# A change to a kernel

A Trainium2 kernel in raw Bass. Each change is traced through the code before it is run; then its result is given, and at the end why.

## The inputs

From the reference program:

~~~python
kernel_name = 'mk_flamingo_gated_d4_seqx_r8_2cd954'
~~~

The reference program's inputs, by name, type and shape:

~~~text
x: float32 [32, 64, 256]
ctx_2048: float32 [32, 64, 256]
mask_BxS2_bk0: bool [32, 64]
g_xattn: float32 [4]
g_ffn: float32 [4]
L0_ffn_gate_w: float32 [8, 256]
L0_ffn_w1: float32 [8, 256, 176]
L0_ffn_w3: float32 [8, 256, 176]
L0_ffn_w2: float32 [8, 176, 256]
L0_ffn_sw1: float32 [256, 352]
L0_ffn_sw3: float32 [256, 352]
L0_ffn_sw2: float32 [352, 256]
L1_xattn_Wq: float32 [256, 256]
L1_xattn_Wg: float32 [256, 256]
L1_xattn_bg: float32 [256]
L1_xattn_Wkv: float32 [512, 256]
L1_xattn_Wo: float32 [256, 256]
L1_ffn_router_w: float32 [8, 256]
L1_ffn_gate_w: float32 [8, 512, 256]
L1_ffn_up_w: float32 [8, 512, 256]
L1_ffn_down_w: float32 [8, 256, 512]
L2_xattn_Wq: float32 [256, 256]
L2_xattn_Wk: float32 [64, 256]
L2_xattn_Wv: float32 [64, 256]
L2_xattn_Wfc: float32 [256, 256]
L2_xattn_bfc: float32 [256]
L2_ffn_W1: float32 [7, 256, 256]
L2_ffn_Wg: float32 [7, 256, 256]
L2_ffn_W2: float32 [7, 256, 256]
L2_ffn_Ws1: float32 [256, 256]
L2_ffn_Wsg: float32 [256, 256]
L2_ffn_Ws2: float32 [256, 256]
L2_ffn_gate_w: float32 [256, 7]
L2_ffn_gate_b: float32 [7]
L2_ffn_biases: float32 [7]
L3_xattn_decay: float32 []
L3_xattn_W_in: float32 [256, 256]
L3_xattn_b_in: float32 [256]
L3_xattn_W_out: float32 [256, 256]
L3_xattn_b_out: float32 [256]
L3_xattn_gamma: float32 [256]
L3_xattn_beta: float32 [256]
L3_ffn_w1: float32 [1024, 256]
L3_ffn_w2: float32 [256, 1024]
~~~

## The kernel

This version passes the check below. Parts that the changes do not touch are left out, as marked.

~~~python
from contextlib import ExitStack
import numpy as np
import concourse.bass as bass
from concourse import mybir
ACT = mybir.ActivationFunctionType
ALU = mybir.AluOpType
AX = mybir.AxisListType
F32 = mybir.dt.float32
F32R = mybir.dt.float32r
BF16 = mybir.dt.bfloat16
F16 = mybir.dt.float16
I32 = mybir.dt.int32
# ... lines 13 to 15 left out
P = 128
D = 256
DC = D // P
BATCH, SEQ = 32, 64
TOK = BATCH * SEQ
TILES = TOK // P
# ... lines 22 to 40 left out
def build_program(nc, io):
    ctx = ExitStack()
    with ctx:
# ... lines 44 to 50 left out
        ident = sb("ident", [P, P])
# ... lines 52 to 70 left out
        work = sb("work", [P, WORK])
# ... lines 72 to 80 left out
        bank_pair = [ctx.enter_context(nc.psum_tensor(f"bank{2 * i}{2 * i + 1}", [P, 2, 512], F32)) for i in range(4)]
        bank = [bank_pair[i // 2][:, i % 2, :] for i in range(8)]
        def over(name, base, at, shape, dt=F32):
# ... lines 84 to 120 left out
        def hold(eng, s, value):
            eng.wait_ge(s, value)
            eng.sem_inc(passed, 1)
# ... lines 124 to 142 left out
        const_set, gates_set, ident_set = sem("const_set"), sem("gates_set"), sem("ident_set")
# ... lines 144 to 152 left out
        def setup_gpsimd(pool):
            pool.memset(ident[:, :], 0.0).then_inc(const_set, 1)
# ... lines 155 to 158 left out
            pool.affine_select(out=ident[:, :], in_=ident[:, :], compare_op=ALU.not_equal, fill=1.0, base=0,
                               pattern=[[-1, P]], channel_multiplier=1).then_inc(ident_set, 1)
            pool.wait_ge(ident_set, 1)
            pool.tensor_copy(identb[:, :], ident[:, :]).then_inc(ident_set, 1)
# ... lines 163 to 172 left out
        def make_norm(sublayer, parts=None, split=None, turn=0):
# ... lines 174 to 199 left out
            def vector_tile(dve, t, k, into):
                there = sublayer * TILES + (t // 2 * 2 + 2 if sublayer in (2, 4) else (t - k) + BT)
                if isinstance(t, int):
# ... lines 203 to 207 left out
            def vector_norm(dve, i, into=xn):
                for k in range(BT):
                    vector_tile(dve, i * BT + k, k, into[:, k, :])
# ... lines 211 to 216 left out
            def tensor(pe, i, tiles=xn, at=0):
                for c in range(DC):
                    for k in range(BT):
                        if c == 0:
                            pe.wait_ge(n.xn, (n.first + i) * BT + k + 1)
                        tp = pe.transpose(bank[at + c][:, k * P:(k + 1) * P], tiles[:, k, c * P:(c + 1) * P], ident[:, :])
# ... lines 223 to 232 left out
            n.vector_norm, n.vector_rest, n.tensor, n.scalar = vector_norm, vector_rest, tensor, scalar
# ... lines 234 to 287 left out
        def inside(t):
            return not isinstance(t, int) or 0 <= t < TILES
# ... lines 290 to 293 left out
        def layer0_attention(before, done):
# ... lines 295 to 308 left out
            SOFT, BARRED, CASTS_FROM = 2, 16e30, 6
            IN, SCORE, TURN, OUT = bank[0:2], bank[2:4], bank[4:6], bank[6:8]
# ... lines 311 to 331 left out
            def scalar_in(act, t, k):
                act.wait_ge(s.in_ps, t + 1)
                if not isinstance(t, int) or t >= 2:
# ... lines 335 to 356 left out
            def vector_norm(dve, t, k):
                if not isinstance(t, int) or t >= RING:
                    hold(dve, s.in_ps, t - RING + 1)
                norm.vector_tile(dve, t, k, xn[:, k, :])
            def vector(dve):
# ... lines 362 to 376 left out
                for t in range(2):
                    vector_norm(dve, t, t)
                masks()
                def step(t, k):
                    j = k % 2
                    k2 = (k + 2) % RING
                    if inside(t + 2):
                        vector_norm(dve, t + 2, k2)
# ... lines 385 to 395 left out
                    if inside(t - 2):
# ... lines 397 to 400 left out
                        dve.scalar_tensor_tensor(x_tile(t - 2), OUT[j][:, 0:D], scale[:, j:j + 1], x_tile(t - 2), ALU.mult, ALU.add).then_inc(done, 1)
# ... lines 402 to 404 left out
            def tensor_in(pe, t, k):
# ... lines 406 to 408 left out
                if not isinstance(t, int) or t >= 2:
                    hold(pe, s.inT, t - 1)
                for c in range(DC):
                    pe.transpose(IN[k % 2][:, c * P:(c + 1) * P], xn[:, k, c * P:(c + 1) * P], ident[:, :])
                for c in range(DC):
                    tp = pe.transpose(IN[k % 2][:, D + c * P:D + (c + 1) * P], context[:, t, c * P:(c + 1) * P], ident[:, :])
                tp.then_inc(s.in_ps, 1)
            def tensor(pe):
                tensor_in(pe, 0, 0)
                def step(t, k):
# ... lines 419 to 431 left out
                    if inside(t - 1):
                        hold(pe, s.exp, t)
                        pe.transpose(TURN[1 - j][:, 0:P], prob[:, 1 - j, :], ident[:, :]).then_inc(s.probT_ps, 1)
                    if inside(t - 2):
                        hold(pe, s.probT, t - 1)
                        if not inside(t):
                            hold(pe, done, t - 3)
                        pe.matmul(OUT[j][:, 0:D], probT[:, j, :], context[:, t - 2, :], start=True, stop=True).then_inc(s.out, 1)
# ... lines 440 to 444 left out
        def make_router(name, use, lay, experts, w_rows, dram_w, dram_b=None, dram_bias=None):
# ... lines 446 to 488 left out
            def tensor_weights(pe):
                if w_rows:
                    pe.wait_ge(r.loaded, loads)
                    for c in range(DC):
                        tp = pe.transpose(bank[4][:, c * E:(c + 1) * E], w_in[0:E, c * P:(c + 1) * P], ident[0:E, 0:E])
# ... lines 494 to 503 left out
            def tensor_turn(pe, i):
                hold(pe, r.logitsT, first_block + i + 1)
                for k in range(BT):
                    tp = pe.transpose(bank[5][:, k * E:(k + 1) * E], logitsT[0:E, k * P:(k + 1) * P], ident[0:E, 0:E])
                tp.then_inc(r.turned_ps, 1)
# ... lines 509 to 521 left out
        whole_sems = sems("whole", "raw size total chain ternary tern shifted w_tp w up relu once prod peak pair rate turned "
                            "wholeT down acc")
        tern_raw = sems("tern_raw", "0 1 2")
        def make_ternary():
            w = Names()
            E, I = 8, 512
# ... lines 528 to 833 left out
        PAIRS, BACK_PAIRS = TILES // 2, ((0, 1), (1, 2), (2, 4), (4, 8))
# ... lines 835 to 865 left out
        def sorted_experts(name, sublayer, split, turn, gate, before, done, g, experts, top, inner, shared_inner, router_args, at,
                           load_shared, load_routed, steps_at, beside):
            E, K, I, SI, NT = experts, top, inner, shared_inner, g.NT
# ... lines 869 to 872 left out
            NC = len(chunks)
            UNITS = BLOCKS * NC
# ... lines 875 to 919 left out
            y_back = over(name + "_back", xhi_at, 0, [P, PAIRS, K, 2, D])
# ... lines 921 to 989 left out
            def sync(sp):
# ... lines 991 to 1024 left out
                for x, (a, b) in enumerate(BACK_PAIRS):
# ... lines 1026 to 1029 left out
                    for c in range(a, b):
                        for k in range(K):
                            sp.dma_start(y_back[:, (c + PAIRS // 2) % PAIRS, k], rows[c, k]).then_inc(s.back[x], 16)
            def gpsimd(pool):
                pool.wait_ge(*before)
# ... lines 1035 to 1083 left out
            def scalar(act):
                act.wait_ge(*before)
# ... lines 1086 to 1096 left out
                for u in range(UNITS):
# ... lines 1098 to 1206 left out
            def vector(dve):
                dve.wait_ge(*before)
# ... lines 1209 to 1223 left out
                for u in range(UNITS):
# ... lines 1225 to 1256 left out
                dve.sem_inc(done, TILES)
            def combine_tile(dve, t):
                c = t // 2
                for x, (a, b) in enumerate(BACK_PAIRS):
                    if t == 2 * a:
                        dve.wait_ge(s.back[x], 16 * K * (b - a))
                for k in range(K):
                    dve.tensor_tensor(X[:, t, :], X[:, t, :], y_back[:, (c + PAIRS // 2) % PAIRS, k, t % 2, :], ALU.add).then_inc(s.acc, 1)
                    dve.wait_ge(s.acc, K * t + k + 1)
                dve.bn_stats(ln_stat[:, t, :], X[:, t, :]).then_inc(s.stat, 1)
                dve.wait_ge(s.stat, 2 * t + 1)
                dve.bn_aggr(ln_mv[:, t, :], ln_stat[:, t, :]).then_inc(s.stat, 1)
# ... lines 1269 to 1272 left out
            layer0_tail.combine_tile, layer0_tail.combined, layer0_tail.all_out = combine_tile, combined, all_out
# ... lines 1274 to 1312 left out
            def tensor_in(pe, j):
# ... lines 1314 to 1316 left out
                for c in range(DC):
                    tp = pe.transpose(bank[j % 2][:, c * P:(c + 1) * P], got[:, j % IN_RING, c * P:(c + 1) * P], ident[:, :])
                tp.then_inc(s.in_ps, 1)
            def tensor(pe):
                pe.wait_ge(*before)
# ... lines 1322 to 1331 left out
                for u in range(UNITS + 1):
                    if u < UNITS:
# ... lines 1334 to 1341 left out
                hold(pe, p.hid, UNITS)
# ... lines 1343 to 1349 left out
                for j in range(NT + 2):
# ... lines 1351 to 1363 left out
                    if 1 <= j <= NT:
# ... lines 1365 to 1368 left out
                        for c in range(DC):
                            if c == 0:
                                beside.tensor(pe, j, bank[4 + i % 2])
                            tp = pe.transpose(bank[4 + i % 2][0:KR, c * P:(c + 1) * P], act32[:, i % 2, c * KR:(c + 1) * KR], ident[:, :])
# ... lines 1373 to 1388 left out
        def layer0_experts(before, done):
# ... lines 1390 to 1431 left out
            return sorted_experts("f0", 1, 0, 0, gates[:, 4:5], before, done, sorted0, EXPERTS, 2, L0_I, SHARED, (True, io["L0_ffn_gate_w"]),
                                  at, load_shared, load_routed, steps_at, beside)
        def layer1_attention(before, done):
            HEADS = 16
# ... lines 1436 to 1438 left out
            UP_FRONT, LATER = 4, 1
# ... lines 1440 to 1456 left out
            (
                s.mask, s.ones, s.in_ps, s.inT, s.keyq_ps, s.val_ps, s.neg, s.grown, s.keyq, s.values,
                s.gate, s.sum_ps, s.sum, s.num, s.den, s.att, s.attT_ps, s.attT, s.out, s.part, s.parts
            ) = late.of("mask ones in_ps inT keyq_ps val_ps neg grown keyq values gate sum_ps sum num den att "
                     "attT_ps attT out part parts")
# ... lines 1462 to 1464 left out
            IN, KEYQ, VAL, SUM, NUM, OUT = bank[0], bank[1], bank[2], (bank[3], bank[4]), bank[5], bank[6]
# ... lines 1466 to 1487 left out
            def gpsimd(pool):
# ... lines 1489 to 1498 left out
                pool.wait_ge(*before)
                for c in range(PAIRS):
                    layer0_tail.combined(pool, 2 * c + 2)
                    if c == PAIRS - 1:
# ... lines 1503 to 1507 left out
            def scalar(act):
# ... lines 1509 to 1514 left out
                def step(t, k):
                    j = k % 2
                    if inside(t - 2):
                        act.wait_ge(s.attT_ps, t - 1)
                        act.activation(attendedT[:, j, :], OUT[:, 0:D], ACT.Copy).then_inc(s.attT, 1)
# ... lines 1520 to 1534 left out
            def vector_norm(dve, t, k):
                norm.vector_tile(dve, t, k, xn[:, k, :])
            def vector_bias(dve):
# ... lines 1538 to 1546 left out
                link(dve.tensor_scalar(bias_parts, bias_part[:, 0, :], ident[0:3, 0:1], None, ALU.mult))
                link(dve.scalar_tensor_tensor(bias_parts, bias_part[:, 1, :], ident[0:3, 1:2], bias_parts, ALU.mult, ALU.add))
                dve.scalar_tensor_tensor(bias_parts, bias_part[:, 2, :], ident[0:3, 2:3], bias_parts, ALU.mult, ALU.add).then_inc(s.parts, 1)
            def vector(dve):
                dve.wait_ge(*before)
                dve.sem_inc(norm.stat, 2 * TILES)
                dve.memset(values[:, :, :, P:AUG].rearrange("p j c h -> p (j c) h"), 1.0).then_inc(s.ones, 1)
                for t in range(UP_FRONT):
                    layer0_tail.combine_tile(dve, t)
                for t in range(2):
                    vector_norm(dve, t, t)
                vector_bias(dve)
                dve.wait_ge(s.mask, 5)
                def step(t, k):
                    j = k % 2
                    if inside(t + 2):
                        if not isinstance(t, int) or t >= 2:
                            dve.wait_ge(s.in_ps, t - 1)
                        vector_norm(dve, t + 2, (k + 2) % RING)
# ... lines 1566 to 1575 left out
                    if inside(t - 2):
                        dve.wait_ge(s.out, t - 1)
                        dve.scalar_tensor_tensor(x_tile(t - 2), OUT[:, D:2 * D], gates[:, 1:2], x_tile(t - 2), ALU.mult, ALU.add).then_inc(done, 1)
# ... lines 1579 to 1581 left out
                    if inside(t + UP_FRONT):
                        layer0_tail.combine_tile(dve, t + UP_FRONT)
                    if inside(t - 1):
# ... lines 1585 to 1593 left out
                        dve.tensor_tensor(attended[:, 1 - j, :].rearrange("p (h e) -> p h e", h=HEADS), scaled[:, 1 - j, :].rearrange("p (h e) -> p h e", h=HEADS),
                                          per_den[:, 1 - j, :].unsqueeze(2).to_broadcast([P, HEADS, HD]), ALU.mult).then_inc(s.att, 1)
# ... lines 1596 to 1598 left out
                    if inside(t - 2):
                        hold(dve, done, before[1] + t - 1)
                        next_stat(dve, t - 2)
                every_tile(dve, step)
            def tensor_in(pe, t, k):
                hold(pe, ctx_here[k], t // RING * 16 + 16 if isinstance(t, int) else (t - k) * (16 // RING) + 16)
                hold(pe, norm.xn, norm.first * BT + t + 1)
                for c in range(DC):
                    pe.transpose(IN[:, c * P:(c + 1) * P], xn[:, k, c * P:(c + 1) * P], ident[:, :])
                for c in range(DC):
                    tp = pe.transpose(IN[:, D + c * P:D + (c + 1) * P], ctx_in[:, k, c * P:(c + 1) * P], ident[:, :])
                tp.then_inc(s.in_ps, 1)
            def tensor(pe):
                pe.wait_ge(weight.loaded, was.loaded + 16 * 5)
                for j, (_, _, a0, n) in enumerate(weights):
                    for c in range(DC):
                        for a in range(n):
                            at = (c * n + a) * P
                            tp = pe.transpose(bank[j + at // 512][:, at % 512:at % 512 + P], raw_w[:, a0 + a, c * P:(c + 1) * P], ident[:, :])
                    tp.then_inc(weight.turned, 1)
                pe.wait_ge(weight.ready, was.ready + DC * len(weights))
                pe.wait_ge(*before)
# ... lines 1621 to 1624 left out
                def step(t, k):
# ... lines 1626 to 1639 left out
                    if inside(t - 2):
                        hold(pe, s.attT, t - 1)
                        for c in range(DC):
                            mm = pe.matmul(OUT[:, D:2 * D], attendedT[:, j, c * P:(c + 1) * P], wo[:, c, :], start=c == 0, stop=c == DC - 1)
# ... lines 1644 to 1673 left out
                    if inside(t - 1):
                        hold(pe, s.att, t)
                        if not isinstance(t, int) or t >= 2:
                            hold(pe, done, before[1] + t - 1)
                        for c in range(DC):
                            tp = pe.transpose(OUT[:, c * P:(c + 1) * P], attended[:, 1 - j, c * P:(c + 1) * P], ident[:, :])
                        tp.then_inc(s.attT_ps, 1)
# ... lines 1681 to 1683 left out
        def make_quant(use, lay, scratch, dst):
# ... lines 1685 to 1705 left out
            def tensor(pe, i):
# ... lines 1707 to 1709 left out
                for c in range(DC):
                    for k in range(BT):
                        tp = pe.transpose(bank[6 + c][:, k * P:(k + 1) * P], shifted[:, i % 2, k, c * P:(c + 1) * P], ident[:, :])
# ... lines 1713 to 1720 left out
        layer2_early, layer1_tail = Names(), Names()
        layer2_weights, layer2_entry = Names(), Names()
        def layer1_experts(before, done):
            E, K, I = 8, 2, 512
            IC = I // P
# ... lines 1726 to 1739 left out
            (
                s.raw, s.size, s.total, s.chain, s.gate, s.tern, s.shifted, s.w_tp, s.w, s.up, s.relu, s.once,
                s.prod, s.peak, s.pair, s.rate, s.turned, s.wholeT, s.down, s.acc1
# ... lines 1743 to 1746 left out
            PAIRS = (NT + 1) // 2
# ... lines 1748 to 1767 left out
            wholeT = over("f1_wholeT", xhi_at, 5376, [P, 2, I], BF16)
# ... lines 1769 to 1783 left out
            after.up = after.relu = after.peak = after.wholeT = after.down = after.shifted = after.turned = NT
            after.pair = after.rate = PAIRS
            after.acc = TILES
            after.chain = chain0 + 4 * ((NT + QUAD - 1) // QUAD) + PAIRS
# ... lines 1788 to 1795 left out
            def gpsimd(pool):
                pool.wait_ge(*before)
# ... lines 1798 to 1851 left out
            def scalar_back(act, j):
# ... lines 1853 to 1855 left out
                act.activation(wholeT[:, j % 2, :], bank[5 + j % 2][:, :], ACT.Copy, bias=-MAGIC).then_inc(s.wholeT, 1)
# ... lines 1857 to 1862 left out
            def scalar(act):
                act.wait_ge(*before)
# ... lines 1865 to 1956 left out
            def vector(dve):
                dve.wait_ge(*before)
# ... lines 1959 to 1980 left out
                dve.sem_inc(done, TILES)
            def combine_tile(dve, t):
                for c, (a, b) in enumerate(BACK):
                    if t == a:
                        dve.wait_ge(s.back[c % 4], 16 * K * (c // 4 + 1))
                for k in range(K):
                    dve.scalar_tensor_tensor(X[:, t, :], y_back[:, k, t % BACK_SLOTS, :], sorter.share[:, k, t:t + 1], X[:, t, :],
                                             ALU.mult, ALU.add).then_inc(s.acc[k], 1)
                    dve.wait_ge(s.acc[k], t + 1)
                dve.bn_stats(ln_stat[:, t, :], X[:, t, :]).then_inc(s.stat, 1)
                dve.wait_ge(s.stat, 2 * t + 1)
                dve.bn_aggr(ln_mv[:, t, :], ln_stat[:, t, :]).then_inc(s.stat, 1)
            def combined(eng, tiles):
                eng.wait_ge(s.stat, 2 * tiles)
            layer1_tail.combine_tile, layer1_tail.combined = combine_tile, combined
# ... lines 1996 to 2025 left out
            def tensor_turn(pe, j):
                pe.wait_ge(s.shifted, j + 1)
                if j >= 2:
                    pe.wait_ge(s.wholeT, j - 1)
                for c in range(IC):
                    tp = pe.transpose(bank[5 + j % 2][:, c * P:(c + 1) * P], shifted[:, j % 2, c * P:(c + 1) * P], ident[:, :])
                tp.then_inc(s.turned, 1)
            def tensor_down(pe, j, at):
                pe.wait_ge(s.wholeT, j + 1)
                if j:
                    pe.wait_ge(s.out, j)
                for c in range(IC):
                    mm = pe.matmul(bank[7][:, 0:D], wholeT[:, j % 2, c * P:(c + 1) * P], weights[:, ds(at + (DOWN * MAT + c * D), D)],
# ... lines 2039 to 2041 left out
            def tensor(pe):
                pe.wait_ge(*before)
# ... lines 2044 to 2079 left out
        def layer2_attention(before, done):
            HEADS, GROUPS, HD = 32, 8, 8
            GD = GROUPS * HD
            PAIRS = HEADS // GROUPS // 2
            UNITS = BATCH * PAIRS
            QB = 4
            DEVIATIONS_AT = {1: (2,), 2: (3,), 3: (4,), 4: (5,), 5: (6, 7)}
            WEIGHTS_AT = {1: (0,), 2: (1,), 3: (2,), 5: (3, 4), 6: (5,), 7: (6,)}
            UP_FRONT = 4
            PARTS = BATCH // QB
            PT = QB * SEQ // P
            SLOTS = 2 * QB
            ROUND = SLOTS * PAIRS
# ... lines 2093 to 2102 left out
            SCORES = 2 * PAIRS
            score, prob, probT = lay(SCORES, GROUPS * SEQ), lay(2, GROUPS * SEQ), lay(2, GROUPS * SEQ)
            top, inv = lay(2, GROUPS), lay(2 * PAIRS, GROUPS)
            attended, attendedT = lay(2, PAIRS * GD), lay(2, 2, SEQ)
            band, in_group, in_half = lay(2, GROUPS), lay(GROUPS), lay(HALF)
            readT = lay(2, PAIRS * P)
# ... lines 2109 to 2111 left out
            (
                s.fold, s.group, s.ones, s.bias, s.biased, s.ctx_ps, s.cT, s.x_ps, s.xT, s.kv_ps, s.kT,
                s.vblk, s.q_ps, s.qT, s.kblk, s.score, s.top, s.shifted, s.exp, s.probT_ps, s.probT, s.readT_ps, s.readT, s.read, s.inv, s.att, s.attT_ps,
                s.attT, s.out
            ) = late.of("fold group ones bias biased ctx_ps cT x_ps xT kv_ps kT vblk q_ps qT kblk score top "
                     "shifted exp probT_ps probT readT_ps readT read inv att attT_ps attT out")
# ... lines 2118 to 2123 left out
            SOFT, IN, TURN, READ, OUT = (bank_pair[0], bank_pair[2]), bank[2], bank[3], bank[6], bank[7]
            def inside(i, x, units):
                return not isinstance(i, int) or 0 <= x < units
            def over_units(eng, step, last):
                for x in range(ROUND):
                    step(0, x)
                with eng.Fori(0, UNITS // ROUND - 2) as i:
                    for x in range(ROUND, 2 * ROUND):
                        step(i, x)
                for x in range(UNITS - ROUND, UNITS + last):
                    step(0, x)
            def nth(i, x, per):
                return i * (ROUND // per) + x // per
            def soft(x):
                at = x // PAIRS % 2 * HALF * SEQ
                return SOFT[x % PAIRS][:, :, at:at + HALF * SEQ]
            PART = QB * PAIRS
            BATCH_U, TILE_U = PAIRS, 2 * PAIRS
# ... lines 2142 to 2160 left out
            def sync(sp):
                tiles = io["ctx_2048"].rearrange("b s d -> (b s) d").rearrange("(t p) d -> t p d", p=P)
                layer2_weights.sync_first(sp)
                for i in range(1, TILES // RING):
                    for k in range(RING):
                        sp.wait_ge(s.ctx_ps, (i - 1) * (RING // PT) + k // PT + 1)
# ... lines 2167 to 2170 left out
                sp.wait_ge(s.score, UNITS // TILE_U)
# ... lines 2172 to 2174 left out
            def gpsimd(pool):
# ... lines 2176 to 2188 left out
                def biased(h):
                    for e in range(PT):
                        t = h * PT + e
                        pool.wait_ge(norm.xn, norm.first * BT + t + 1)
                        pool.tensor_tensor(x_tile(t), x_tile(t), bias, ALU.add).then_inc(s.biased, 1)
                def keys(h):
                    n = [P, HALF, SEQ]
                    for b in range(QB):
                        pool.wait_ge(s.kT, h + 1)
                        if not isinstance(h, int) or h:
# ... lines 2199 to 2201 left out
                pool.wait_ge(*before)
                def deviations(h):
                    layer1_tail.combined(pool, 2 * h + 2)
# ... lines 2205 to 2222 left out
            def scalar_context(act, h, at):
                act.wait_ge(s.ctx_ps, h + 1)
                for c in range(DC):
                    got = IN[:, c * QB * SEQ:(c + 1) * QB * SEQ].rearrange("p (b t) -> p b t", b=QB)
                    act.activation(cT[:, c], got.unsqueeze(2).to_broadcast([P, QB, 2, SEQ]), ACT.Copy).then_inc(s.cT, 1)
            FIRST_TOKENS, FIRST_QUERIES = (IN, TURN), (READ, OUT)
# ... lines 2229 to 2238 left out
            def scalar_keys(act, h, at):
                act.wait_ge(s.kv_ps, h + 1)
                if not isinstance(h, int) or h:
# ... lines 2242 to 2273 left out
            def scalar(act):
                act.wait_ge(weight.loaded, was.loaded + 16 * 5)
                for a in range(DC):
                    cols = raw_f[:, a, :].rearrange("p (g q m d) -> p m q g d", g=GROUPS, q=PAIRS, m=2)
                    for m in range(2):
                        act.activation(fold_f[:, a, m, :].rearrange("p (q g d) -> p q g d", q=PAIRS, g=GROUPS), cols[:, m], ACT.Copy).then_inc(s.fold, 1)
                act.wait_ge(weight.turned, was.turned + 1)
                for c in range(DC):
                    cols = bank[0][:, c * D:(c + 1) * D].rearrange("p (g q m d) -> p m q g d", g=GROUPS, q=PAIRS, m=2)
                    for m in range(2):
                        act.activation(wqT[:, c, m, :].rearrange("p (q g d) -> p q g d", q=PAIRS, g=GROUPS), cols[:, m], ACT.Copy).then_inc(weight.ready, 1)
                act.activation(flat(wfT), bank[1][:, :], ACT.Copy).then_inc(weight.ready, 1)
                for half in range(2):
                    act.activation(wkT[:, :, half * GD:(half + 1) * GD], bank[2][:, 0:DC * GD].rearrange("p (c k) -> p c k", c=DC), ACT.Copy).then_inc(weight.ready, 1)
                act.activation(flat(wvT), bank[2][:, DC * GD:2 * DC * GD], ACT.Copy).then_inc(weight.ready, 1)
                act.wait_ge(s.ones, 3)
                for stage in (scalar_context, scalar_keys):
                    stage(act, 0, 0)
                for stage in (scalar_first_tokens, scalar_first_queries):
                    for e in range(PT):
                        stage(act, e)
                def step(i, x):
                    if inside(i, x, UNITS):
                        act.wait_ge(s.shifted, i * ROUND + x + 1)
                        act.activation(prob[:, x % 2, :], score[:, x % SCORES, :], ACT.Exp, scale=HD ** -0.5).then_inc(s.exp, 1)
# ... lines 2299 to 2308 stand in the diff
                        act.activation(readT[:, (x - 2) // 2 % 2, :], READ[:, 0:PAIRS * P], ACT.Copy).then_inc(s.readT, 1)
                    if x >= ENTRY_FROM:
                        scalar_entry(act, x)
                over_units(act, step, 10)
            def vector_norm(dve, t, k):
                norm.vector_tile(dve, t, k, xn[:, k, :])
            def vector(dve):
                dve.wait_ge(*before)
                dve.sem_inc(norm.stat, 2 * TILES)
                for t in range(UP_FRONT - 1):
                    layer1_tail.combine_tile(dve, t)
# ... lines 2320 to 2329 stand in the diff
                        dve.wait_ge(s.score, nth(i, x, TILE_U) + 1)
                        dve.tensor_reduce(top[:, x % 2, :].rearrange("p (h g) -> p h g", h=HALVES), got, AX.X, ALU.max).then_inc(s.top, 1)
                        dve.wait_ge(s.top, U + 1)
                        if not isinstance(i, int) or x >= SCORES:
# ... lines 2334 to 2341 stand in the diff
                        hold(dve, s.read, t + 1)
                        dve.reciprocal(inv, got[:, :, :, HD]).then_inc(s.inv, 1)
# ... lines 2344 to 2349 stand in the diff
                        dve.wait_ge(s.biased, t + 1)
                        dve.scalar_tensor_tensor(x_tile(t), OUT[:, 2 * P:2 * P + D], gates[:, 2:3], x_tile(t), ALU.mult, ALU.add).then_inc(done, 1)
                        hold(dve, done, before[1] + t + 1)
                        next_stat(dve, t)
                    if x >= ENTRY_FROM:
                        vector_entry(dve, x)
                for x in range(UNITS + 11):
                    step(0, x)
            def tensor_context(pe, h, at):
                if not isinstance(h, int) or h:
                    hold(pe, s.qT, h + 1)
                for e in range(PT):
                    k = at * PT + e
                    hold(pe, ctx_here[k], RING_LOADS + h * 8 - at * 8 + 16)
                for c in range(DC):
                    for e in range(PT):
                        tp = pe.transpose(IN[:, (c * PT + e) * P:(c * PT + e + 1) * P], ctx_in[:, at * PT + e, c * P:(c + 1) * P], ident[:, :])
                tp.then_inc(s.ctx_ps, 1)
            def tensor_first_tokens(pe, e):
# ... lines 2369 to 2372 left out
                for c in range(DC):
                    tp = pe.transpose(FIRST_TOKENS[e][:, c * P:(c + 1) * P], xn[:, e, c * P:(c + 1) * P], ident[:, :])
# ... lines 2375 to 2381 left out
            def tensor_tokens(pe, h, at):
                hold(pe, norm.xn, norm.first * BT + h * PT + PT)
                hold(pe, s.cT, h * DC + DC)
                for c in range(DC):
                    for e in range(PT):
                        tp = pe.transpose(IN[:, (c * PT + e) * P:(c * PT + e + 1) * P], xn[:, at * PT + e, c * P:(c + 1) * P], ident[:, :])
                tp.then_inc(s.x_ps, 1)
            def tensor_keys(pe, h, at):
                if isinstance(h, int) and h == 0:
# ... lines 2391 to 2407 left out
            def tensor_scores(pe, i, x):
                if isinstance(i, int) and x < PART:
                    hold(pe, s.qT, x // TILE_U + 1)
                elif x % PART == 0:
                    hold(pe, s.qT, nth(i, x, PART) + 2)
                hold(pe, s.kblk, nth(i, x, BATCH_U) + 2)
                if not isinstance(i, int) or x >= TILE_U:
                    hold(pe, s.shifted, i * ROUND + x)
                for b in range(2):
                    slot = (x // PAIRS + b) % SLOTS
                    for pair in range(PAIRS):
# ... lines 2419 to 2424 left out
            def tensor(pe):
                pe.wait_ge(s.fold, 2 * DC)
                for c in range(DC):
                    for a in range(DC):
                        pe.transpose(bank[0][:, c * D + a * P:c * D + (a + 1) * P], raw_q[:, a, c * P:(c + 1) * P], ident[:, :])
                for m in range(2):
                    for a in range(DC):
                        pe.transpose(bank[1][:, m * D + a * P:m * D + (a + 1) * P], fold_f[:, a, m, :], ident[:, :])
                for j, w in enumerate((raw_k, raw_v)):
                    for c in range(DC):
                        at = (j * DC + c) * GD
                        tp = pe.transpose(bank[2][:, at:at + GD], w[0:GD, c * P:(c + 1) * P], ident[0:GD, 0:GD])
                tp.then_inc(weight.turned, 1)
                pe.wait_ge(weight.ready, was.ready + 2 * DC + 4)
                for stage in (tensor_context, tensor_keys):
                    stage(pe, 0, 0)
                for e in range(PT):
                    tensor_first_tokens(pe, e)
                for e in range(PT):
                    tensor_first_queries(pe, e)
                    if e == 0:
                        tensor_scores(pe, 0, 0)
                def step(i, x):
                    if x % 2 == 0 and inside(i, x - 2, UNITS):
                        slot, B = (x - 2) // PAIRS % SLOTS, nth(i, x - 2, BATCH_U)
                        hold(pe, s.probT, i * ROUND + x)
                        if not isinstance(B, int) or B:
                            hold(pe, s.readT, B)
                        for pair in range(PAIRS):
                            for c in range(SC):
                                mm = pe.matmul(READ[c * 2 * AUG:(c + 1) * 2 * AUG, pair * P:(pair + 1) * P], vblk[:, slot, c, :],
                                               probT[:, pair, c * P:(c + 1) * P], start=True, stop=True, skip_group_check=True)
                        mm.then_inc(s.readT_ps, 1)
                    if inside(i, x, UNITS):
                        if x % 2 == 1:
                            hold(pe, s.probT, i * ROUND + x)
                        hold(pe, s.exp, i * ROUND + x + 1)
# ... lines 2462 to 2470 stand in the diff
                            for m in range(PAIRS):
# ... lines 2472 to 2490 stand in the diff
                over_units(pe, step, 10)
            return sync, gpsimd, scalar, vector, tensor
        def layer2_experts(before, done):
            E, K, I = 7, 3, 256
            IC = I // P
            NT = K * TILES + E - 1
            UP_COLS, DOWN_AT = 2 * I, DC * 2 * I
            EACH = DOWN_AT + IC * D
            UNITS = BLOCKS * IC
            RANKS_AT = 2
            STAGES, PIECES = 5, 3
            PIECE = EACH // PIECES
            GATHERS = 8
            GATE = gates[:, 6:7]
            tokens = nc.dram_tensor("f2_tokens", (TOK, D), F32, kind="Internal").ap()
            outputs = nc.dram_tensor("f2_outputs", (K * TOK + NT * P, D), F32, kind="Internal").ap()
            p, s = Names(), Names()
            (
# ... lines 2509 to 2624 left out
            def tensor_summary(pe):
                pe.wait_ge(weight.loaded, was_m.loaded + 16 * 4 + 16 * 2)
                for j, w in enumerate((raw_in, raw_out)):
                    for c in range(DC):
                        for a in range(DC):
                            tp = pe.transpose(TURNED[j][:, c * D + a * P:c * D + (a + 1) * P], w[:, a, c * P:(c + 1) * P], ident[:, :])
# ... lines 2631 to 2641 left out
                for c in range(DC):
                    tp = pe.transpose(POOLED_T[:, c * BATCH:(c + 1) * BATCH], pooled_rows[:, c * P:(c + 1) * P], ident[0:BATCH, 0:BATCH])
# ... lines 2644 to 2660 left out
            GROUPS = (slice(0, 2 * BT), slice(2 * BT, 3 * BT), slice(3 * BT, TILES))
# ... lines 2662 to 2683 left out
            def entry_tensor(pe, i, c):
# ... lines 2685 to 2688 left out
                for k in range(BT):
                    if c == 0:
                        pe.wait_ge(norm.xn, (norm.first + i) * BT + k + 1)
                    tp = pe.transpose(ENTRY[i][c][:, k * P:(k + 1) * P], through[i % 2][:, k, c * P:(c + 1) * P], ident[:, :])
# ... lines 2693 to 2727 left out
            def gpsimd(pool):
                pool.wait_ge(*before)
# ... lines 2730 to 2756 left out
            def scalar(act):
# ... lines 2758 to 2773 left out
                for u in range(UNITS):
# ... lines 2775 to 2829 left out
            def vector(dve):
# ... lines 2831 to 2878 left out
                dve.sem_inc(done, TILES)
# ... lines 2880 to 2900 left out
            def tensor_in(pe, j):
# ... lines 2902 to 2904 left out
                for c in range(DC):
                    tp = pe.transpose(bank[j % 2][:, c * P:(c + 1) * P], got[:, j % GATHERS, c * P:(c + 1) * P], ident[:, :])
                tp.then_inc(s.in_ps, 1)
            def tensor(pe):
# ... lines 2909 to 2922 left out
                for u in range(UNITS + 1):
                    if u == RANKS_AT:
                        sorter.tensor_ranks(pe)
                    if UNITS - K <= u < UNITS:
                        sorter.tensor_inverse(pe, u - (UNITS - K))
                    if u < UNITS:
# ... lines 2929 to 2939 left out
                for j in range(NT + 2):
# ... lines 2941 to 2953 left out
                    if 1 <= j <= NT:
# ... lines 2955 to 2960 left out
                        for c in range(IC):
                            tp = pe.transpose(bank[4 + i % 2][:, c * P:(c + 1) * P], act32[:, i % 2, c * P:(c + 1) * P], ident[:, :])
# ... lines 2963 to 2979 left out
        def make_whole_weights():
            w = Names()
            I = 1024
            IC = I // P
# ... lines 2984 to 3036 left out
            def tensor_turn(pe):
                for q in range(4):
                    m, half = divmod(q, 2)
                    pe.wait_ge(whole.tern, was.tern + m + 1)
                    for j in range(IC):
                        at = j * D + half * P if m == UP else (j % 2) * I + (half * IC // 2 + j // 2) * P
                        tp = pe.transpose(bank[q][:, :].bitcast(BF16)[:, j * P:(j + 1) * P], tern[:, m, at:at + P], identb[:, :])
                    tp.then_inc(whole.w_tp, 1)
# ... lines 3045 to 3053 left out
        def layer3_attention(before, done):
# ... lines 3055 to 3088 left out
            def gpsimd(pool):
# ... lines 3090 to 3097 left out
                pool.wait_ge(*before)
# ... lines 3099 to 3119 left out
            def vector(dve):
# ... lines 3121 to 3129 left out
                def outputs(i):
# ... lines 3131 to 3136 left out
                    for k in range(BT):
                        t = i * BT + k
                        dve.wait_ge(s.scaled, t + 1)
                        dve.scalar_tensor_tensor(X[:, t, :], y(t), rstd[:, t:t + 1], X[:, t, :], ALU.mult, ALU.add).then_inc(done, 1)
                    for k in range(BT):
                        dve.wait_ge(done, before[1] + i * BT + k + 1)
# ... lines 3143 to 3183 left out
        def layer3_experts(before, done):
            I = 1024
            IC = I // P
# ... lines 3187 to 3194 left out
            hidden, shifted, wholeT = lay(2, I), lay(2, I), lay(2, I, dt=BF16)
# ... lines 3196 to 3199 left out
            (
                s.raw, s.size, s.total, s.chain, s.ternary, s.tern, s.shifted, s.w_tp, s.w, s.up, s.relu, s.once,
                s.prod, s.peak, s.pair, s.rate, s.turned, s.wholeT, s.down, s.acc
# ... lines 3203 to 3227 left out
            def scalar_gelu(act, T, k):
                act.wait_ge(s.up, was.up + T + 1)
                act.wait_ge(s.shifted, was.shifted + T - 1)
                for h in range(2):
                    act.activation(hidden[:, k % 2, h * HALF:(h + 1) * HALF], bank[2 * (k % 2) + h][:, :], ACT.Gelu,
                                   scale=gelu_scale[:, ds(T, 1)]).then_inc(s.relu, 1)
            def scalar_back(act, T, k):
                act.wait_ge(s.turned, was.turned + T + 1)
                for h in range(2):
                    act.activation(wholeT[:, k % 2, h * HALF:(h + 1) * HALF], bank[4 + h][:, :], ACT.Copy, bias=-MAGIC).then_inc(s.wholeT, 1)
            def vector_peak(dve, T, k):
                j = slice(k % 2, k % 2 + 1)
                dve.wait_ge(s.relu, was.relu + T * 2 + 2)
                dve.tensor_reduce(peak[:, j], hidden[:, k % 2, :], AX.X, ALU.max, apply_absolute_value=True).then_inc(s.peak, 1)
                dve.wait_ge(s.peak, was.peak + T + 1)
                dve.tensor_scalar(unit[:, j], peak[:, j], QUANT_EPS, 1.0 / 127, ALU.max, ALU.mult).then_inc(s.pair, 1)
            def vector_shift(dve, T, k):
                j = slice(k % 2, k % 2 + 1)
                hold(dve, s.pair, was.pair + T * 2 + 1)
                dve.reciprocal(rate[:, j], unit[:, j]).then_inc(s.rate, 1)
                dve.tensor_scalar(out_scale[:, k % BT:k % BT + 1], unit[:, j], out_factor, None, ALU.mult).then_inc(s.pair, 1)
                dve.wait_ge(s.rate, was.rate + T + 1)
                hold(dve, s.turned, was.turned + T - 1)
                dve.tensor_scalar(shifted[:, k % 2, :], hidden[:, k % 2, :], rate[:, j], MAGIC, ALU.mult, ALU.add).then_inc(s.shifted, 1)
            def vector_back(dve, T, k):
                dve.wait_ge(s.down, was.down + T + 1)
                dve.wait_ge(s.pair, was.pair + T * 2 + 2)
                dve.scalar_tensor_tensor(x_tile(T), bank[6 + k % 2][:, 0:D], out_scale[:, k % BT:k % BT + 1], x_tile(T),
                                         ALU.mult, ALU.add).then_inc(s.acc, 1)
            def tensor_up(pe, T, k):
                hold(pe, s.relu, was.relu + T * 2 - 2)
                for h in range(2):
                    for c in range(DC):
                        mm = pe.matmul(bank[2 * (k % 2) + h][:, :], flat(xqT[:, c:c + 1, ds(T * P, P)]), up_w[:, c, h * HALF:(h + 1) * HALF],
                                       start=c == 0, stop=c == DC - 1)
# ... lines 3263 to 3268 stand in the diff
            def tensor_down(pe, T, k):
                hold(pe, s.wholeT, was.wholeT + T * 2 + 2)
                hold(pe, s.acc, was.acc + T - 1)
                for c in range(IC):
                    mm = pe.matmul(bank[6 + k % 2][:, 0:D], wholeT[:, k % 2, c * P:(c + 1) * P], down_w[:, c, :],
                                   start=c == 0, stop=c == IC - 1)
                mm.then_inc(s.down, 1)
            def over_blocks(eng, step):
                step(0, True)
                with eng.Fori(1, BLOCKS - 1) as i:
                    step(i, True)
                step(BLOCKS - 1, False)
            def scalar(act):
                for i in range(2):
                    scalar_norm(act, i)
                for i in range(BLOCKS):
                    if i + 2 < BLOCKS:
                        scalar_norm(act, i + 2)
# ... lines 3287 to 3291 left out
                def step(i, more):
                    for k in range(BT):
                        T = i * BT + k
                        if k + 2 < BT or more:
                            scalar_gelu(act, T + 2, k)
                        scalar_back(act, T, k)
                over_blocks(act, step)
            def vector(dve):
                dve.wait_ge(*before)
# ... lines 3301 to 3309 left out
                def step(i, more):
                    for k in range(BT):
                        T = i * BT + k
                        if k + 1 < BT or more:
                            vector_peak(dve, T + 1, k + 1)
                        if k >= 2 or not isinstance(i, int) or i:
                            vector_back(dve, T - 2, (k - 2) % BT)
                        if k + 1 < BT or more:
                            vector_shift(dve, T + 1, k + 1)
                over_blocks(dve, step)
                for k in range(BT - 2, BT):
                    vector_back(dve, TILES - BT + k, k)
                dve.wait_ge(s.acc, was.acc + TILES)
                dve.sem_inc(done, TILES)
            def tensor(pe):
                for i in range(BLOCKS):
                    quant.tensor(pe, i)
                    if i == 0:
                        pe.wait_ge(s.w, was.w + 4)
                    elif i <= 2:
                        tensor_up(pe, i - 1, i - 1)
                pe.wait_ge(quant.turned, (quant.first + BLOCKS) * DC)
                def step(i, more):
                    for k in range(BT):
# ... lines 3334 to 3342 stand in the diff
        done = sem("done")
        makers = [layer0_attention, layer0_experts, layer1_attention, layer1_experts,
                  layer2_attention, layer2_experts, layer3_attention, layer3_experts]
        sublayers = [make((done, j * TILES), done) for j, make in enumerate(makers)]
        block = ctx.enter_context(nc.Block())
        @block.sync
        def _(sp):
            setup_sync(sp)
            scan_programs[SYNC](sp)
            sublayers[0][SYNC](sp)
            clear_sync(sp, sorted0)
            for sublayer in sublayers[1:]:
                sublayer[SYNC](sp)
        @block.gpsimd
        def _(pool):
            setup_gpsimd(pool)
            scan_programs[GPSIMD](pool)
            clear_gpsimd(pool, sorted0)
# ... lines 3361 to 3401 left out
~~~

## The check

Each version is built for the chip and then run in the instruction-level simulator with its race detector on. The run must end, and the outputs must be finite and agree with the reference within bounds. A version can fail by a data race, a semaphore race, a deadlock, NaN or inf, wrong values, a read of memory that it has not written, or a refusal by the build. The simulator fills memory that was never written with NaN and refuses most reads of bytes that still belong to an earlier tile.

## Change 1, to the kernel above

~~~diff
--- before.py
+++ after.py
@@ -2299,10 +2299,14 @@
                     if inside(i, x - 1, UNITS):
                         act.wait_ge(s.probT_ps, i * ROUND + x)
                         act.activation(probT[:, (x - 1) % 2, :], TURN[:, :], ACT.Copy).then_inc(s.probT, 1)
-                    if x % 4 == 0 and inside(i, x - 8, UNITS):
-                        act.wait_ge(s.attT_ps, nth(i, x - 8, TILE_U) + 1)
+                    if x % 4 == 1 and inside(i, x - 9, UNITS):
+                        act.wait_ge(s.attT_ps, nth(i, x - 9, TILE_U) + 1)
                         act.activation(attendedT, OUT[:, 0:2 * P].rearrange("p (b m t) -> p m b t", b=2, m=2), ACT.Copy).then_inc(s.attT, 1)
-                    if 1 <= x % PART <= 4 and inside(i, x + PART, UNITS):
+                    if x == 1:
+                        scalar_context(act, 1, 1)
+                    if x % PART == 0 and x and inside(i, x + PART, UNITS):
+                        scalar_context(act, nth(i, x, PART) + 1, (x // PART + 1) % 2)
+                    if 2 <= x % PART <= 4 and inside(i, x + PART, UNITS):
                         scalar_stages[x % PART - 1](act, nth(i, x, PART) + 1, (x // PART + 1) % 2)
                     if x % 2 == 0 and inside(i, x - 2, UNITS):
                         act.wait_ge(s.readT_ps, nth(i, x - 2, BATCH_U) + 1)
@@ -2320,10 +2324,11 @@
                 for t in range(PT):
                     vector_norm(dve, t, t)
                 layer1_tail.combine_tile(dve, UP_FRONT - 1)
+                def part_norm(h):
+                    for e in range(PT):
+                        vector_norm(dve, h * PT + e, h % 2 * PT + e)
+                part_norm(1)
                 def step(i, x):
-                    if x % PART == 0 and inside(i, x + PART, UNITS):
-                        for e in range(PT):
-                            vector_norm(dve, (nth(i, x, PART) + 1) * PT + e, (x // PART + 1) % 2 * PT + e)
                     if inside(i, x, UNITS):
                         U = i * ROUND + x
                         got = soft(x).rearrange("p h (g k) -> p h g k", g=HALF)
@@ -2334,8 +2339,10 @@
                             dve.wait_ge(s.exp, U - SCORES + 1)
                         dve.tensor_tensor(score[:, x % SCORES, :].rearrange("p (h g k) -> p h g k", h=HALVES, g=HALF), got,
                                           top[:, x % 2, :].rearrange("p (h g) -> p h g", h=HALVES).unsqueeze(3).to_broadcast([P, HALVES, HALF, SEQ]), ALU.subtract).then_inc(s.shifted, 1)
-                        if x % 3 == 1 and UP_FRONT + x // 3 < TILES:
-                            layer1_tail.combine_tile(dve, UP_FRONT + x // 3)
+                        if x == 1:
+                            layer1_tail.combine_tile(dve, UP_FRONT)
+                        if x % TILE_U == TILE_U - 1 and UP_FRONT + 1 + x // TILE_U < TILES:
+                            layer1_tail.combine_tile(dve, UP_FRONT + 1 + x // TILE_U)
                     if x % 4 == 1 and inside(i, x - 9, UNITS):
                         t = nth(i, x - 9, TILE_U)
                         got = OUT[:, :].rearrange("p (m g a) -> p m g a", m=2 * PAIRS, g=GROUPS)
@@ -2344,6 +2351,8 @@
                         dve.wait_ge(s.inv, t + 1)
                         dve.tensor_tensor(attended.rearrange("p b (m g d) -> p (b m) g d", m=PAIRS, g=GROUPS), got[:, :, :, 0:HD],
                                           inv.unsqueeze(3).to_broadcast([P, 2 * PAIRS, GROUPS, HD]), ALU.mult).then_inc(s.att, 1)
+                    if x % PART == PART - 1 and x + 1 + PART < UNITS:
+                        part_norm(x // PART + 2)
                     if x % 4 == 3 and inside(i, x - 11, UNITS):
                         t = nth(i, x - 11, TILE_U)
                         dve.wait_ge(s.out, t + 1)
@@ -2462,9 +2471,9 @@
                         for c in range(SC):
                             tp = pe.transpose(TURN[:, c * P:(c + 1) * P], prob[:, x % 2, c * P:(c + 1) * P], ident[:, :])
                         tp.then_inc(s.probT_ps, 1)
-                    if x % 4 == 1 and inside(i, x - 5, UNITS):
-                        t = nth(i, x - 5, TILE_U)
-                        hold(pe, s.readT, 2 * nth(i, x - 5, TILE_U) + 2)
+                    if x % 4 == 2 and inside(i, x - 6, UNITS):
+                        t = nth(i, x - 6, TILE_U)
+                        hold(pe, s.readT, 2 * t + 2)
                         if not isinstance(t, int) or t:
                             hold(pe, done, before[1] + t)
                         for j in range(2):
@@ -2472,19 +2481,23 @@
                                 at = (j * PAIRS + m) * P
                                 tp = pe.transpose(OUT[:, at:at + P], readT[:, j, m * P:(m + 1) * P], ident[:, :])
                         tp.then_inc(s.read, 1)
-                    if x % 4 == 3 and inside(i, x - 7, UNITS):
-                        hold(pe, s.att, nth(i, x - 7, TILE_U) + 1)
+                    if x % 4 == 0 and inside(i, x - 8, UNITS):
+                        hold(pe, s.att, nth(i, x - 8, TILE_U) + 1)
                         for j in range(2):
                             tp = pe.transpose(OUT[:, j * P:(j + 1) * P], attended[:, j], ident[:, :])
                         tp.then_inc(s.attT_ps, 1)
-                    if x % 4 == 0 and inside(i, x - 8, UNITS):
-                        hold(pe, s.attT, nth(i, x - 8, TILE_U) + 1)
+                    if x % 4 == 1 and inside(i, x - 9, UNITS):
+                        hold(pe, s.attT, nth(i, x - 9, TILE_U) + 1)
                         for m in range(2):
                             mm = pe.matmul(OUT[:, 2 * P:2 * P + D], attendedT[:, m].rearrange("p b t -> p (b t)"), wfT[:, m, :], start=m == 0, stop=m == 1)
                         mm.then_inc(s.out, 1)
                     if x in ENTRY_TURNS:
                         layer2_entry.tensor(pe, *ENTRY_TURNS[x])
-                    if x % PART < 4 and inside(i, x + PART, UNITS):
+                    if x == 0:
+                        tensor_context(pe, 1, 1)
+                    if x % PART == PART - 1 and inside(i, x + 1 + PART, UNITS):
+                        tensor_context(pe, nth(i, x + 1, PART) + 1, ((x + 1) // PART + 1) % 2)
+                    if 1 <= x % PART < 4 and inside(i, x + PART, UNITS):
                         tensor_stages[x % PART](pe, nth(i, x, PART) + 1, (x // PART + 1) % 2)
                     if x % TILE_U == 1 and inside(i, x + 3, UNITS):
                         tensor_scores(pe, i, x + 3)
@@ -3263,6 +3276,7 @@
                 mm.then_inc(s.up, 1)
             def tensor_turn(pe, T, k):
                 hold(pe, s.shifted, was.shifted + T + 1)
+                hold(pe, s.wholeT, was.wholeT + T * 2)
                 for c in range(IC):
                     tp = pe.transpose(bank[4 + c // 4][:, c % 4 * P:(c % 4 + 1) * P], shifted[:, k % 2, c * P:(c + 1) * P], ident[:, :])
                 tp.then_inc(s.turned, 1)
@@ -3334,9 +3348,9 @@
                         T = i * BT + k
                         if k + 2 < BT or more:
                             tensor_up(pe, T + 2, k)
+                        tensor_turn(pe, T, k)
                         if k or not isinstance(i, int) or i:
                             tensor_down(pe, T - 1, (k - 1) % BT)
-                        tensor_turn(pe, T, k)
                 over_blocks(pe, step)
                 tensor_down(pe, TILES - 1, BT - 1)
             return sync, gpsimd, scalar, vector, tensor
~~~

### Trace

1. The diff, in order.
- Scalar: the `attendedT` copy moves from `x % 4 == 0` to `x % 4 == 1`. `scalar_context` moves to x = 1, then to `x % PART == 0`.
- Vector: `part_norm(1)` runs before the loop, and later parts run at `x % PART == PART - 1`, ahead of the residual block (xn slots, norm.xn).
- Vector: `combine_tile` goes from every third unit to x = 1 and then `x % TILE_U == 3`.
- PE: the OUT `read` transposes of `readT` move from `x % 4 == 1` to `2`. The attended transposes move from 3 to 0, and the output matmul from 0 to 1 (bank 7; read, attT_ps, out).
- PE: `tensor_context` moves to x = 0, then to `x % PART == 7` (bank 2, ctx_ps).
- Layer 3: `tensor_turn` gains a hold on `s.wholeT` and is issued before `tensor_down(T - 1)`.

2. Constants: PAIRS = 2, UNITS = 64, PT = 2, ROUND = 16, PART = 8, BATCH_U = 2, TILE_U = 4, SCORES = 4. Scalar and PE run x = 0..15, then x = 16..31 with i = 0, 1, then x = 48..73. Vector runs x = 0..74 in plain Python.

3. Are all context parts issued once? On PE, x = 0 gives h = 1, x = 7 gives 2 and x = 15 gives 3. Loop x = 23 and 31 give 2i+4 and 2i+5, so 4, 5, 6, 7. At x = 55, `inside` tests 64 and stops. On Scalar, x = 1 gives 1, x = 8 gives 2, loop x = 16 and 24 give 2i+3 and 2i+4, and x = 48 gives 7. The sets match.

4. Can early context overwrite IN? `hold(pe, s.qT, h + 1)` is still inside `tensor_context`. For h = 2 it needs 3: two first-query counts plus part 1, whose query stage is issued at PE x = 3 and Scalar x = 4. PE at x = 7 is past both. Scalar's `cT` overwrite waits for `s.ctx_ps` at h+1, which follows the earlier key matmuls on PE. That closes IN and cT.

5. Are tiles combined before they are normalised? Tiles 0..3 come before `part_norm(1)`, tile 4 at x = 1, and tile 5+m at x = 4m+3. `part_norm(2)` at x = 7 needs tiles through 5, and tile 6 is done. `part_norm(7)` at x = 47 needs tile 15, combined at x = 43. The xn slots of part 3 (written at x = 15) were read by `tensor_tokens(1)` at PE x = 1, while DVE has waited on the fourth score group, issued at PE x = 9. The order holds. Pool's placement of `deviations` is left out, so nothing is claimed from it.

6. The OUT chain for tile t. PE read is at 4t+6, DVE attended at 4t+9, PE attended transposes at 4t+8, Scalar copy at 4t+9, PE matmul at 4t+9 and DVE residual at 4t+11. Each is joined by `s.read`, `s.att`, `s.attT_ps`, `s.attT`, `s.out` and then `done`. PE read(t) waits for done of t-1, at DVE x = 4t+7. DVE there needs score groups issued by PE x = 4t+1, out(t-1) from PE x = 4t+5 and exp of unit 4t+3; all precede PE x = 4t+6. No cycle shows in the printed lines. The last trips (66, 68, 69, 71) fall inside the ranges. Bank 7 is serialised.

7. The other operand of the moved read is `readT`, declared `lay(2, PAIRS * P)`: two slots. The read block uses both: `readT[:, j, m * P:(m + 1) * P]` for j = 0, 1. Scalar fills slot `(x - 2) // 2 % 2` at even x, after `s.readT_ps` reaches `nth(i, x - 2, BATCH_U) + 1`. Who holds back the refill until PE has read the slot?

8. Earlier order, tile 0: the read transposes stood at PE x = 5. The READ matmul for batch 2 stood at PE x = 6, and its `mm.then_inc(s.readT_ps, 1)` made the count 3. Scalar at x = 6 waits for 3 and writes slot (6-2)//2 % 2 = 0. Matmuls complete in program order on TensorE, as the Trainium skill's TensorE page states. So count 3 implied that the transposes of slot 0 were finished.

9. New order, tile 0, PE x = 6. The step opens with `if x % 2 == 0 and inside(i, x - 2, UNITS)`: hold probT 6, hold readT 2, READ matmuls of batch 2, readT_ps becomes 3. Then come hold exp 7 and the prob transposes of unit 6. Only after that does `if x % 4 == 2 and inside(i, x - 6, UNITS)` transpose `readT` slots 0 and 1. The increment that releases the overwrite now precedes the reads.

10. Does another Scalar wait close the gap? At x = 6 Scalar does exp (shifted 7), then probT of unit 5 (probT_ps 6, from PE x = 5). The 1, 0 and 2..4 branches are not taken for x % 8 = 6. The readT branch follows with its wait for readT_ps 3 alone. None of these follows the read transposes, and `s.read` is waited on by DVE, not Scalar. The copy into slot 0 and the transposes from slot 0 are unordered.

11. Middle trip, t = 2, PE x = 14: the matmul of batch 6 raises readT_ps to 7, then PE holds `done` for tile 1, which DVE gives at x = 15. Scalar at x = 14 can overwrite slot 0 meanwhile, so batch 6 may well replace batch 4 before it is read. For odd t, x % 8 = 2 adds a token stage on Scalar, but it consumes PE work issued at x % 8 = 1, so it supplies no order. The fault recurs for nearly every tile; the last, x = 66, has no new batch (`inside(64)` fails).

12. Slot 1: batch 2t+3 is produced at PE x = 4t+8, after the read block. Its refill is ordered by readT_ps. Only slot 0 is exposed.

13. Layer 3: turn(T) writes banks 4 and 5, read by `scalar_back(T - 1)`, whose two increments reach was + 2T; the new hold covers exactly that. `wholeT` slot T % 2 was last read by down(T-2), issued at step T-1 before turn(T), and Scalar waits for `turned`. Shift(T) sits in vector step T-1 and needs down(T-3), from PE step T-2. Closed.

14. Weighing: the contexts, norms, bank 7 and layer 3 close on printed lines. The `readT` slot 0 overwrite lacks an order on every schedule, first at x = 6. Wrong values could follow from it, but the race detector should meet the unordered pair first. Forecast: a data race between Scalar's `readT` copy and the PE transposes.

Verdict before the run: it fails with a data race (chance of passing: 4 in 100).

### Result

The version failed with a data race.

~~~text
RaceCondition: Single-core race (core 0)
WRITE(work) without proper synchronization with prior op READ(work) which is PE instruction #2597, but this WRITE is only synchronized with PE instructions through #2592.
Prior Instruction I-17404 :  PE Matmult out=[dt.float32@bank67_set+512:[[1024, 128], [1, 128]]] in=[dt.float32@ident_set:[[128, 128], [1, 128]], dt.float32@work_set+10956:[[19600, 128], [1, 128]]] start_tensor_calc=True stop_tensor_calc=True is_transpose=True tile_size=(128, 128) tile_position=(0, 0) 
Current Instruction I-4067 : ACT Activation wait:S[late_21]>=3 out=[dt.float32@work_set+10956:[[19600, 128], [1, 256]]] in=[dt.float32@bank67_set:[[1024, 128], [1, 256]], 0, 1, 0] func=ActivationFunctionType.Copy  update:S[late_22]++1
~~~

## Trying a fix

Steps 9 and 10 found it: the message has ACT I-4067 writing `readT` at work+10956 after `late_21` >= 3, PE synchronized through #2592 only, while transpose #2597 reads that slot. Scalar must wait for `s.read` before refilling slot 0, keeping the moved PE block.

~~~diff
--- before.py
+++ after.py
@@ -2311,4 +2311,6 @@
                     if x % 2 == 0 and inside(i, x - 2, UNITS):
                         act.wait_ge(s.readT_ps, nth(i, x - 2, BATCH_U) + 1)
+                        if x % 4 == 2 and x > 2:
+                            act.wait_ge(s.read, nth(i, x - 2, TILE_U))
                         act.activation(readT[:, (x - 2) // 2 % 2, :], READ[:, 0:PAIRS * P], ACT.Copy).then_inc(s.readT, 1)
                     if x >= ENTRY_FROM:
~~~

At x = 4t + 6 the wait asks for t + 1, which the last transpose of tile t gives, so both slots are free. The new risk is a cycle: that transpose waits for `done` from DVE x = 4t + 7, whose own wait for exp goes only through unit 4t + 3. The kernel before the change tied this copy to the same `done`. What remains is a second fault in the moved stages or in lines left out. Chance of passing: 85 in 100.

The patched version passed the check.

The pass confirms that the wait closes the race without a deadlock; the patched version was not run on a chip. The wait for `s.read` at t + 1 cures the fault and leaves the PE move whole. Scalar's copy at x = 4t + 6 now follows the last transpose of tile t, and so `done` of tile t - 1, as it did before the change. By the printed lines, moving the PE block above the READ matmuls in the same step would serve too. The layer 3 hunks were not tested alone.

## Why change 1 failed

Another engine may refill a buffer slot only when its waits imply that the slot's last read has finished. Before the change, program order on PE supplied this through `s.readT_ps`: the transposes stood at x = 5, ahead of the increment of `s.readT_ps` at x = 6.

A chip could be harmed: engines meet only through semaphores, so batch 2 can replace batch 0 before tile 0 is read; such a run was not made.

The trace in hindsight. The forecast was right. Steps 8 to 10 decided it, and they hold.

Steps 4, 5 and 11 place the query and token stages by `tensor_stages` and `scalar_stages`, whose contents are left out, so their closings are partly inferred.

The patched version keeps the change whole, so the context, norm, bank 7 and layer 3 moves of steps 3 to 6 and 13 raised no complaint in the simulator. The trace named no second fault, and none showed.

To carry over. When PE reads of a two-slot buffer move later in program order, check whether they now stand behind the PE increment that lets another engine refill the slot; that increment's place after the reads may have been their only protection.
